# Start-up spread over all eight PSUM banks, ternary weight work moved to VectorE, and slot order changed on VectorE and GpSimd

A Trainium2 kernel in raw Bass, reviewed for correctness before it was run.

## The reference

~~~python
import numpy as np
import jax
import jax.numpy as jnp
def _softmax(x, axis=-1):
    return jax.nn.softmax(x, axis=axis)
def _gelu(x):
    return jax.nn.gelu(x, approximate=True)
def _silu(x):
    return jax.nn.silu(x)
def _sigmoid(x):
    return jax.nn.sigmoid(x)
def _layernorm(x, axis=-1, eps=1e-05):
    m = jnp.mean(x, axis=axis, keepdims=True)
    v = jnp.var(x, axis=axis, keepdims=True)
    return (x - m) / jnp.sqrt(v + eps)
def _scatter_add(tgt, idx, src, axis=0):
    return tgt.at[idx].add(src)
def _segment_sum(src, seg, n):
    return jax.ops.segment_sum(src, seg, n)
kernel_name = 'mk_xattn_ffn_d1_seqx_r2_9a7529'
def setup_inputs(seed: int=0):
    np.random.seed(seed)
    _w = jnp.asarray
    def _rec_inputs():
        import jax
        import jax.numpy as jnp
        _rk = jax.random.key(seed)
        x = -0.0003929 + 0.9999 * jax.random.normal(jax.random.fold_in(_rk, 1), (4, 1024, 512), jnp.float32)
        _lenS = 1024 - jax.random.randint(jax.random.fold_in(_rk, 7), (4,), 0, max(1, 1024 // 4) + 1, jnp.int32)
        _lenS2 = 1024 - jax.random.randint(jax.random.fold_in(_rk, 8), (4,), 0, max(1, 1024 // 4) + 1, jnp.int32)
        _ctx_1024P = jax.random.normal(jax.random.fold_in(_rk, 11), (4, 16, 512), jnp.float32)
        _ctx_1024c = jax.random.dirichlet(jax.random.fold_in(_rk, 511), 0.3 * jnp.ones((16,), jnp.float32), (4, 1024))
        _ctx_1024t = jnp.einsum('bsk,bkd->bsd', _ctx_1024c, _ctx_1024P)
        _ctx_1024t = _ctx_1024t * jax.lax.rsqrt(jnp.mean(jnp.square(_ctx_1024t)) + 1e-12) * 0.953939
        ctx_1024 = 2.81802e-05 + 1.00001 * (_ctx_1024t + 0.3 * jax.random.normal(jax.random.fold_in(_rk, 611), (4, 1024, 512), jnp.float32))
        return (x, ctx_1024)
    x, ctx_1024 = _rec_inputs()
    def _L0_xattn_setup():
        import jax, jax.numpy as jnp
        import numpy as np
        B, L, D = (4, 2048, 512)
        key = jax.random.key(seed)
        k1, k2 = jax.random.split(key)
        Q = jax.random.normal(k1, (B, L, D), dtype=jnp.float32)
        K = jax.random.normal(k2, (B, L, D), dtype=jnp.float32)
        return {'Q': Q, 'K': K}
    _L0_xattn_all = _L0_xattn_setup()
    _L0_xattn_in = {k: v for k, v in _L0_xattn_all.items() if k in ()}
    del _L0_xattn_all
    def _L0_ffn_setup():
        import jax, jax.numpy as jnp
        import numpy as np
        IN_FEATURES = 512
        ACT_BITS = 4
        def _hadamard(size: int) -> np.ndarray:
            h = np.array([[1.0]], dtype=np.float64)
            while h.shape[0] < size:
                h = np.block([[h, h], [h, -h]])
            return (h / np.sqrt(size)).astype(np.float32)
        def _quantize_activations(x, bits=ACT_BITS):
            pos = 2 ** (bits - 1) - 1
            neg = 2 ** (bits - 1)
            scale = jnp.clip(jnp.max(jnp.abs(jax.lax.stop_gradient(x)), axis=-1, keepdims=True), 1e-05) / pos
            q = jnp.clip(jnp.round(x / scale), -neg, pos) * scale
            return x + jax.lax.stop_gradient(q - x)
        def _ternary_quantize_ste(w):
            scale = jnp.clip(jnp.mean(jnp.abs(jax.lax.stop_gradient(w)), axis=1, keepdims=True), 1e-05)
            n = w / scale
            tern = jnp.where(n > 0.5, 1.0, jnp.where(n < -0.5, -1.0, 0.0))
            q = tern * scale
            return w + jax.lax.stop_gradient(q - w)
        key = jax.random.key(seed)
        k1, k2 = jax.random.split(key)
        x = jax.random.normal(k1, (8, 4096, IN_FEATURES), dtype=jnp.float32)
        bound = 1.0 / np.sqrt(IN_FEATURES)
        weight = jax.random.uniform(k2, (512, IN_FEATURES), dtype=jnp.float32, minval=-bound, maxval=bound)
        return {'x': x, 'weight': weight}
    _L0_ffn_all = _L0_ffn_setup()
    _L0_ffn_in = {k: v for k, v in _L0_ffn_all.items() if k in ('weight',)}
    del _L0_ffn_all
    return {'x': x, 'ctx_1024': ctx_1024, 'L0_ffn_weight': _L0_ffn_in['weight']}
def reference(x, ctx_1024, L0_ffn_weight):
    import jax
    import jax.numpy as jnp
    def _L0_xattn_ref(Q, K):
        import jax, jax.numpy as jnp
        import numpy as np
        B, L, D = (4, 2048, 512)
        scores = jnp.einsum('btd,bsd->bts', K, K)
        Lq = Q.shape[1]
        mask = jnp.tril(jnp.ones((Lq, Lq), dtype=scores.dtype))
        scores = scores * mask[None, :, :]
        Q_proj = jnp.einsum('bts,bsd->btd', scores, Q)
        return Q + Q_proj
    def _L0_ffn_ref(x, weight):
        import jax, jax.numpy as jnp
        import numpy as np
        IN_FEATURES = 512
        ACT_BITS = 4
        def _hadamard(size: int) -> np.ndarray:
            h = np.array([[1.0]], dtype=np.float64)
            while h.shape[0] < size:
                h = np.block([[h, h], [h, -h]])
            return (h / np.sqrt(size)).astype(np.float32)
        def _quantize_activations(x, bits=ACT_BITS):
            pos = 2 ** (bits - 1) - 1
            neg = 2 ** (bits - 1)
            scale = jnp.clip(jnp.max(jnp.abs(jax.lax.stop_gradient(x)), axis=-1, keepdims=True), 1e-05) / pos
            q = jnp.clip(jnp.round(x / scale), -neg, pos) * scale
            return x + jax.lax.stop_gradient(q - x)
        def _ternary_quantize_ste(w):
            scale = jnp.clip(jnp.mean(jnp.abs(jax.lax.stop_gradient(w)), axis=1, keepdims=True), 1e-05)
            n = w / scale
            tern = jnp.where(n > 0.5, 1.0, jnp.where(n < -0.5, -1.0, 0.0))
            q = tern * scale
            return w + jax.lax.stop_gradient(q - w)
        H = jnp.asarray(_hadamard(IN_FEATURES))
        xh = x @ H
        xq = _quantize_activations(xh)
        wq = _ternary_quantize_ste(weight)
        return jnp.einsum('bsi,oi->bso', xq, wq)
    x = x + _L0_xattn_ref(_layernorm(x, axis=-1), ctx_1024)
    x = x + _L0_ffn_ref(_layernorm(x, axis=-1), L0_ffn_weight)
    return x
_drawn_inputs = setup_inputs
def setup_inputs(seed=0):
    import zlib
    import numpy as np
    out = dict(_drawn_inputs(seed))
    spreads = {}
    factors = {'L0_ffn_weight': 200.0}
    for name, (base, spread) in spreads.items():
        noise = np.random.default_rng([zlib.crc32(name.encode()), seed]).standard_normal(out[name].shape)
        drawn = base * np.exp(spread * noise) if base else spread * noise
        out[name] = jnp.asarray(drawn.astype(out[name].dtype))
    for name, factor in factors.items():
        out[name] = (out[name] * factor).astype(out[name].dtype)
    return out
~~~

## The kernel before

This version passed the check below.

~~~python
from contextlib import ExitStack
import concourse.bass as bass
from concourse import mybir
ALU = mybir.AluOpType
ACT = mybir.ActivationFunctionType
AX_X = mybir.AxisListType.X
F32 = mybir.dt.float32
F32R = mybir.dt.float32r
BF16 = mybir.dt.bfloat16
P = 128
B, L, D = 4, 1024, 512
NT = L // P
NC = D // P
HALF = L // 2
HT = NT // 2
EPS = 1e-5
QPOS, QNEG = 7.0, -8.0
QMIN = 1e-5
ROUND = 1.5 * 2.0**23
CONSTS = 3 * 16
ITEMS = [("kt", j) for j in range(NT)] + [("s0", j) for j in range(HT)] + [("s1", j) for j in (0, 1, 2, 3, 5, 4, 6, 7)]
NI = len(ITEMS)
SLOTS = NT + 2
FRONT_A = [[(0, 14)], [(0, 15)], [(0, 17)], [(0, 18), (0, 19)], [(1, 0)], [(1, 2)], [(1, 4)], [(1, 6)],
           [(1, 8)], [(1, 10), (1, 11), (1, 12)]]
FRONT_B = [[], [(0, 16)], [], [], [(1, 1)], [(1, 3)], [(1, 5)], [(1, 7)],
           [(1, 9)], [(1, 13)]]
EARLY = 14
AHEAD = 2
def score_span(kind, j):
    low, high = (0, HALF) if kind == "s0" else (HALF, L)
    return max(low, P * j), high
def score_base(kind, j):
    return sum(score_span(kind, i)[1] - score_span(kind, i)[0] for i in range(j))
def has_diagonal(kind, j):
    return kind != "kt" and score_span(kind, j)[0] == P * j
def diagonals_before(b, k):
    return NT * b + sum(has_diagonal(*ITEMS[i]) for i in range(k))
def build(nc, x_in, ctx_in, w_in, ident_in, had_in, mask_in, out):
    with ExitStack() as stack:
        def sb(name, shape, dt=F32):
            return stack.enter_context(nc.sbuf_tensor(name, shape, dt))
        def sem(name):
            return stack.enter_context(nc.semaphore(name))
        def bank(name):
            return stack.enter_context(nc.psum_tensor(name, [P, D], F32))
        ps_item = [bank(f"ps_item{i}") for i in range(2)]
        ps_att = [bank(f"ps_att{i}") for i in range(2)]
        ps_ut = bank("ps_ut")
        ps_had = bank("ps_had")
        ps_qt = bank("ps_qt")
        ps_ffn = bank("ps_ffn")
        ident = sb("ident", [P, P])
        ident_r = sb("ident_r", [P, P], F32R)
        had = sb("had", [P, P])
        had_r = sb("had_r", [P, P], F32R)
        mask = sb("mask", [P, P])
        mean_scales = sb("mean_scales", [P, 2])
        minus_half = sb("minus_half", [P, 1])
        round_up = sb("round_up", [P, 1])
        round_down = sb("round_down", [P, 1])
        eps = sb("eps", [P, 2])
        ones = sb("ones", [P, P])
        w_raw = sb("w_raw", [P, NC, D])
        w_abs = sb("w_abs", [P, NC])
        w_scale = sb("w_scale", [P, NC])
        w_thr = sb("w_thr", [P, NC])
        w_nthr = sb("w_nthr", [P, NC])
        w_above = sb("w_above", [P, NC, D], BF16)
        w_below = sb("w_below", [P, NC, D], BF16)
        w_tern = sb("w_tern", [P, NC, D])
        w_diag = sb("w_diag", [P, NC, P])
        w_t = sb("w_t", [P, NC, D], BF16)
        w_row = sb("w_row", [P, D])
        k_raw = sb("k_raw", [P, NT, D])
        kt_hi = sb("kt_hi", [P, NC, L], F32R)
        kt_lo = sb("kt_lo", [P, NC, L], F32R)
        x_raw = sb("x_raw", [P, NT, D])
        q_hi = sb("q_hi", [P, NT, D], F32R)
        q_lo = sb("q_lo", [P, NT, D], F32R)
        n_half = {"s0": score_base("s0", HT), "s1": score_base("s1", NT)}
        a_hi = {h: sb(f"a_hi_{h}", [P, n], F32R) for h, n in n_half.items()}
        a_lo = {h: sb(f"a_lo_{h}", [P, n], F32R) for h, n in n_half.items()}
        q_full = sb("q_full", [P, 2, D])
        z = sb("z", [P, 4, D])
        pairs = sb("pairs", [P, 2, NC, P])
        u = sb("u", [P, 2, NC, P])
        ut_hi = sb("ut_hi", [P, D], F32R)
        ut_lo = sb("ut_lo", [P, D], F32R)
        junk = sb("junk", [P, D])
        v = sb("v", [P, D])
        qt = sb("qt", [P, NC, P], BF16)
        y = sb("y", [P, 4, D])
        bn = sb("bn", [P, NT, 6])
        mv = sb("mv", [P, NT, 2])
        var_eps = sb("var_eps", [P, NT])
        rstd = sb("rstd", [P, NT])
        z_sum = sb("z_sum", [P, NT])
        z_mean = sb("z_mean", [P, NT, 2])
        z_sq = sb("z_sq", [P, NT])
        z_sq_eps = sb("z_sq_eps", [P, NT])
        z_rstd = sb("z_rstd", [P, NT])
        h_max = sb("h_max", [P, NT])
        h_top = sb("h_top", [P, NT])
        h_inv = sb("h_inv", [P, NT])
        q_inv = sb("q_inv", [P, NT])
        q_scale = sb("q_scale", [P, NT])
        const_in = sem("const_in")
        weight_in = sem("weight_in")
        k_in = [sem(f"k_in{j}") for j in range(NT)]
        x_in_sem = [sem(f"x_in{j}") for j in range(NT)]
        stored = [sem(f"stored{i}") for i in range(4)]
        item_done = sem("item_done")
        att_done = sem("att_done")
        ut_done = sem("ut_done")
        had_done = sem("had_done")
        qt_done = sem("qt_done")
        ffn_done = sem("ffn_done")
        wt_done = sem("wt_done")
        item_hi = sem("item_hi")
        q_hi_done = sem("q_hi_done")
        sq_done = sem("sq_done")
        ut_hi_done = sem("ut_hi_done")
        v_done = sem("v_done")
        qt_copied = sem("qt_copied")
        wt_copied = sem("wt_copied")
        dve_const = sem("dve_const")
        masked = sem("masked")
        item_lo = sem("item_lo")
        bn_done = sem("bn_done")
        mv_done = sem("mv_done")
        q_done = sem("q_done")
        z_done = sem("z_done")
        z_mean_done = sem("z_mean_done")
        u0_done = sem("u0_done")
        ut_lo_done = sem("ut_lo_done")
        max_done = sem("max_done")
        top_done = sem("top_done")
        inv_done = sem("inv_done")
        q_inv_done = sem("q_inv_done")
        clipped = sem("clipped")
        y_scaled = sem("y_scaled")
        w_step = sem("w_step")
        w_row_done = sem("w_row_done")
        w_abs_done = sem("w_abs_done")
        w_cmp = sem("w_cmp")
        w_tern_done = sem("w_tern_done")
        pool_const = sem("pool_const")
        var_eps_done = sem("var_eps_done")
        rstd_done = sem("rstd_done")
        q_lo_done = sem("q_lo_done")
        pairs_done = sem("pairs_done")
        u_done = sem("u_done")
        z_eps_done = sem("z_eps_done")
        z_rstd_done = sem("z_rstd_done")
        y_done = sem("y_done")
        k_rows = ctx_in.rearrange("b (j p) d -> p (b j) d", p=P)
        x_rows = x_in.rearrange("b (j p) d -> p (b j) d", p=P)
        out_rows = out.rearrange("b (j p) d -> p (b j) d", p=P)
        def f32(ap):
            return ap.bitcast(F32)
        def item_parts(k):
            kind, j = ITEMS[k]
            ps = ps_item[k % 2]
            if kind == "kt":
                rows = slice(P * j, P * j + P)
                return ps[:].rearrange("p (c t) -> p c t", c=NC), kt_hi[:, :, rows], kt_lo[:, :, rows]
            first, end = score_span(kind, j)
            at = score_base(kind, j)
            cols = slice(at, at + end - first)
            return ps[:, 0:end - first], a_hi[kind][:, cols], a_lo[kind][:, cols]
        block = stack.enter_context(nc.Block())
        @block.sync
        def _(sp):
            def load_k(b, j):
                sp.dma_start(k_raw[:, j:j + 1, :], k_rows[:, bass.ds(NT * b + j, 1), :]).then_inc(k_in[j], 16)
            def load_x(b, j):
                sp.dma_start(x_raw[:, j:j + 1, :], x_rows[:, bass.ds(NT * b + j, 1), :]).then_inc(x_in_sem[j], 16)
            def batch(b, last):
                for s in range(SLOTS):
                    if not last and s < HT:
                        for j in (2 * s, 2 * s + 1):
                            sp.wait_ge(item_done, NI * b + j + 1)
                            load_k(b + 1, j)
                    if not last and s < NT:
                        sp.wait_ge(z_done, NT * b + s + 1)
                        load_x(b + 1, s)
                    if s >= 3:
                        i = s - 3
                        sp.wait_ge(y_done, NT * b + i + 1)
                        sp.dma_start(out_rows[:, bass.ds(NT * b + i, 1), :], y[:, i % 4:i % 4 + 1, :]).then_inc(
                            stored[i % 4], 16)
                i = NT - 1
                sp.wait_ge(y_done, NT * b + i + 1)
                sp.dma_start(out_rows[:, bass.ds(NT * b + i, 1), :], y[:, i % 4:i % 4 + 1, :]).then_inc(
                    stored[i % 4], 16)
            sp.dma_start(ident[:], ident_in).then_inc(const_in, 16)
            load_k(0, 0)
            load_k(0, 1)
            load_x(0, 0)
            sp.dma_start(had[:], had_in).then_inc(const_in, 16)
            sp.dma_start(mask[:], mask_in).then_inc(const_in, 16)
            for j in range(2, NT):
                load_k(0, j)
            sp.dma_start(w_raw[:], w_in.rearrange("(k p) i -> p k i", p=P)).then_inc(weight_in, 16)
            for j in range(1, NT):
                load_x(0, j)
            with sp.Fori(0, B - 1) as b:
                batch(b, False)
            batch(B - 1, True)
            for i in range(4):
                sp.wait_ge(stored[i], 16 * B * NT // 4)
        @block.tensor
        def _(pe):
            def item(b, k):
                kind, j = ITEMS[k]
                ps = ps_item[k % 2]
                if not (isinstance(b, int) and b == 0 and k < 2):
                    pe.wait_ge(item_lo, NI * b + k - 1)
                if kind == "kt":
                    pe.wait_ge(k_in[j], 16 * b + 16)
                    for c in range(NC):
                        last = nc.tensor.transpose(ps[:, P * c:P * c + P], k_raw[:, j, P * c:P * c + P], ident[:])
                    last.then_inc(item_done, 1)
                    return
                first, end = score_span(kind, j)
                pe.wait_ge(item_lo, NI * b + (HT if kind == "s0" else NT))
                n = end - first
                steps = [(c, l, r) for l, r in ((kt_hi, kt_hi), (kt_hi, kt_lo), (kt_lo, kt_hi)) for c in range(NC)]
                for n_step, (c, l, r) in enumerate(steps):
                    last = nc.tensor.matmul(ps[:, 0:n], l[:, c, P * j:P * j + P], r[:, c, first:end],
                                            start=(n_step == 0), stop=(n_step == len(steps) - 1 and first != P * j))
                if first == P * j:
                    last = nc.tensor.matmul(ps[:, 0:P], ident_r[:], ident_r[:], start=False, stop=True)
                last.then_inc(item_done, 1)
            def attention(b, i, steps):
                kind = "s0" if i < HT else "s1"
                if steps[0] == 0:
                    pe.wait_ge(item_lo, NI * b + max(ITEMS.index((kind, j)) for j in range(i + 1)) + 1)
                    pe.wait_ge(q_lo_done, NT * b + i + 1)
                    pe.wait_ge(q_hi_done, NT * b + i + 1)
                for n in range(*steps):
                    j = n // 3
                    at = score_base(kind, j) + P * i - score_span(kind, j)[0]
                    l, r = ((a_hi, q_hi), (a_hi, q_lo), (a_lo, q_hi))[n % 3]
                    last = nc.tensor.matmul(ps_att[i % 2][:], l[kind][:, at:at + P], r[:, j, :],
                                            start=(n == 0), stop=(n == 3 * i + 2))
                if n == 3 * i + 2:
                    last.then_inc(att_done, 1)
            def transpose_u(b, i):
                pe.wait_ge(u_done, NT * b + i + 1)
                pe.wait_ge(u0_done, NT * b + i + 1)
                for c in range(NC):
                    last = nc.tensor.transpose(ps_ut[:, P * c:P * c + P], u[:, i % 2, c, :], ident[:])
                last.then_inc(ut_done, 1)
            def hadamard(b, i):
                pe.wait_ge(ut_lo_done, NT * b + i + 1)
                for c in range(NC):
                    cols = slice(P * c, P * c + P)
                    nc.tensor.matmul(ps_had[:, cols], ut_hi[:, cols], had_r[:], start=True, stop=False)
                    last = nc.tensor.matmul(ps_had[:, cols], ut_lo[:, cols], had_r[:], start=False, stop=True)
                last.then_inc(had_done, 1)
            def transpose_q(b, i):
                pe.wait_ge(clipped, NT * b + i + 1)
                for c in range(NC):
                    last = nc.tensor.transpose(ps_qt[:, P * c:P * c + P], v[:, P * c:P * c + P], ident[:])
                last.then_inc(qt_done, 1)
            def ffn(b, i):
                pe.wait_ge(qt_copied, NT * b + i + 1)
                pe.wait_ge(y_scaled, NT * b + i)
                for c in range(NC):
                    last = nc.tensor.matmul(ps_ffn[:], qt[:, c, :], w_t[:, c, :], start=(c == 0), stop=(c == NC - 1))
                last.then_inc(ffn_done, 1)
            def front(b, items, last):
                for off, k in items:
                    if not (last and off):
                        item(b + off, k)
            def batch(b, last):
                for s in range(SLOTS):
                    total = 3 * (s + 1)
                    first = total - 7 if HT <= s < NT else total if s == 0 else 0
                    if s == 0:
                        attention(b, s, (0, first))
                    front(b, FRONT_A[s], last)
                    if s and first:
                        attention(b, s, (0, first))
                    if 1 <= s <= NT:
                        transpose_u(b, s - 1)
                    if s >= 2:
                        transpose_q(b, s - 2)
                    front(b, FRONT_B[s], last)
                    if 0 < s < NT:
                        attention(b, s, (first, total))
                    if s >= 2:
                        ffn(b, s - 2)
                    if 1 <= s <= NT:
                        hadamard(b, s - 1)
            pe.wait_ge(const_in, CONSTS)
            for k in range(NT):
                item(0, k)
            pe.wait_ge(dve_const, 2)
            for k in range(NT, EARLY):
                item(0, k)
            for c in range(NC):
                pe.wait_ge(w_tern_done, NC)
                if c >= 2:
                    pe.wait_ge(wt_copied, c - 1)
                for k in range(NC):
                    last = nc.tensor.transpose(ps_att[c % 2][:, P * k:P * k + P], w_tern[:, k, P * c:P * c + P], ident[:])
                last.then_inc(wt_done, 1)
            pe.wait_ge(w_step, NC + 3)
            for k in range(NC):
                last = nc.tensor.matmul(ps_ffn[:, P * k:P * k + P], ones[:], w_diag[:, k, :], start=True, stop=True)
            last.then_inc(wt_done, 1)
            pe.wait_ge(wt_copied, NC)
            with pe.Fori(0, B - 1) as b:
                batch(b, False)
            batch(B - 1, True)
        @block.scalar
        def _(act):
            def item(b, k):
                ps, hi, _ = item_parts(k)
                if has_diagonal(*ITEMS[k]):
                    act.wait_ge(masked, diagonals_before(b, k) + 1)
                else:
                    act.wait_ge(item_done, NI * b + k + 1)
                nc.scalar.copy(hi, ps).then_inc(item_hi, 1)
            def values_hi(b, i):
                act.wait_ge(q_done, NT * b + i + 1)
                nc.scalar.copy(q_hi[:, i, :], q_full[:, i % 2, :]).then_inc(q_hi_done, 1)
            def square(b, i):
                act.wait_ge(z_mean_done, NT * b + i + 1)
                nc.scalar.activation(junk[:], z[:, i % 4, :], ACT.Square, bias=z_mean[:, i, 0:1],
                                     accum_out=z_sq[:, i:i + 1]).then_inc(sq_done, 1)
            def split_u(b, i):
                act.wait_ge(ut_done, NT * b + i + 1)
                nc.scalar.copy(ut_hi[:], ps_ut[:]).then_inc(ut_hi_done, 1)
            def quantise(b, i):
                act.wait_ge(q_inv_done, NT * b + i + 1)
                nc.scalar.activation(v[:], ps_had[:], ACT.Identity, bias=round_up[:],
                                     scale=q_inv[:, i:i + 1]).then_inc(v_done, 1)
            def copy_qt(b, i):
                act.wait_ge(qt_done, NT * b + i + 1)
                nc.scalar.activation(qt[:], ps_qt[:].rearrange("p (c t) -> p c t", c=NC), ACT.Identity,
                                     bias=round_down[:]).then_inc(qt_copied, 1)
            def front(b, items, last):
                for off, k in items:
                    if not (last and off):
                        item(b + off, k)
            def batch(b, last):
                for s in range(SLOTS):
                    if 1 <= s <= NT:
                        square(b, s - 1)
                    if s >= 2:
                        quantise(b, s - 2)
                    front(b, FRONT_A[s], last)
                    if 1 <= s <= NT:
                        split_u(b, s - 1)
                    if s >= 2:
                        copy_qt(b, s - 2)
                    if HT <= s < NT:
                        front(b, FRONT_B[s], last)
                    if s + AHEAD < NT:
                        values_hi(b, s + AHEAD)
                    if s >= NT and not last:
                        values_hi(b + 1, s - NT)
                    if not HT <= s < NT:
                        front(b, FRONT_B[s], last)
            for k in range(4):
                item(0, k)
            values_hi(0, 0)
            for k in range(4, NT):
                item(0, k)
            act.wait_ge(weight_in, 16)
            for k in range(NC):
                nc.scalar.activation(w_above[:, k, :], w_raw[:, k, :], ACT.Abs, accum_out=w_abs[:, k:k + 1]).then_inc(w_abs_done, 1)
            for k in range(NT, EARLY):
                item(0, k)
                if k == NT:
                    values_hi(0, 1)
            for c in range(NC):
                act.wait_ge(wt_done, c + 1)
                nc.scalar.copy(w_t[:, c, :], ps_att[c % 2][:]).then_inc(wt_copied, 1)
            act.wait_ge(pool_const, 5)
            with act.Fori(0, B - 1) as b:
                batch(b, False)
            batch(B - 1, True)
        @block.vector
        def _(dve):
            def item(b, k):
                ps, hi, lo = item_parts(k)
                if has_diagonal(*ITEMS[k]):
                    dve.wait_ge(item_done, NI * b + k + 1)
                    nc.vector.tensor_tensor(ps[:, 0:P], ps[:, 0:P], mask[:], ALU.mult).then_inc(masked, 1)
                dve.wait_ge(item_hi, NI * b + k + 1)
                nc.vector.tensor_tensor(lo, ps, f32(hi), ALU.subtract).then_inc(item_lo, 1)
            def statistics(b, i):
                dve.wait_ge(x_in_sem[i], 16 * b + 16)
                nc.vector.bn_stats(bn[:, i, :], x_raw[:, i, :])
            def mean_variance(i):
                nc.vector.bn_aggr(mv[:, i, :], bn[:, i, :]).then_inc(mv_done, 1)
            def values(b, i):
                dve.wait_ge(rstd_done, NT * b + i + 1)
                nc.vector.tensor_scalar(q_full[:, i % 2, :], x_raw[:, i, :], mv[:, i, 0:1], rstd[:, i:i + 1],
                                        ALU.subtract, ALU.mult).then_inc(q_done, 1)
            def residual(b, i):
                dve.wait_ge(att_done, NT * b + i + 1)
                nc.vector.scalar_tensor_tensor(out=z[:, i % 4, :], in0=ps_att[i % 2][:], scalar=1.0, in1=x_raw[:, i, :],
                                               op0=ALU.mult, op1=ALU.add,
                                               accum_out=z_sum[:, i:i + 1]).then_inc(z_done, 1)
                dve.wait_ge(z_done, NT * b + i + 1)
                nc.vector.tensor_scalar(z_mean[:, i, :], mean_scales[:], z_sum[:, i:i + 1], None,
                                        ALU.mult).then_inc(z_mean_done, 1)
            def first_chunk(b, i):
                dve.wait_ge(pairs_done, 2 * (NT * b + i) + 1)
                dve.wait_ge(z_mean_done, NT * b + i + 1)
                nc.vector.scalar_tensor_tensor(out=u[:, i % 2, 0, :], in0=pairs[:, i % 2, 0, :],
                                               scalar=z_mean[:, i, 1:2], in1=pairs[:, i % 2, 1, :],
                                               op0=ALU.subtract, op1=ALU.add).then_inc(u0_done, 1)
            def split_u(b, i):
                dve.wait_ge(ut_hi_done, NT * b + i + 1)
                nc.vector.tensor_tensor(ut_lo[:], ps_ut[:], f32(ut_hi[:]), ALU.subtract).then_inc(ut_lo_done, 1)
            def row_scale(b, i):
                at = slice(i, i + 1)
                dve.wait_ge(had_done, NT * b + i + 1)
                nc.vector.tensor_reduce(h_max[:, at], ps_had[:], AX_X, ALU.max,
                                        apply_absolute_value=True).then_inc(max_done, 1)
                dve.wait_ge(max_done, NT * b + i + 1)
                dve.wait_ge(z_rstd_done, NT * b + i + 1)
                nc.vector.tensor_scalar(h_top[:, at], h_max[:, at], z_rstd[:, at], QMIN, ALU.mult,
                                        ALU.max).then_inc(top_done, 1)
                dve.wait_ge(top_done, NT * b + i + 1)
                nc.vector.reciprocal(h_inv[:, at], h_top[:, at]).then_inc(inv_done, 1)
                nc.vector.tensor_scalar(q_scale[:, at], h_top[:, at], 1.0 / QPOS, None, ALU.mult)
                dve.wait_ge(inv_done, NT * b + i + 1)
                nc.vector.tensor_scalar(q_inv[:, at], h_inv[:, at], z_rstd[:, at], QPOS, ALU.mult,
                                        ALU.mult).then_inc(q_inv_done, 1)
            def clip(b, i):
                dve.wait_ge(v_done, NT * b + i + 1)
                nc.vector.tensor_scalar(v[:], v[:], ROUND + QNEG, ROUND + QPOS, ALU.max, ALU.min).then_inc(clipped, 1)
            def scale_ffn(b, i):
                dve.wait_ge(ffn_done, NT * b + i + 1)
                dve.wait_ge(stored[i % 4], 16 * (2 * b + i // 4))
                nc.vector.scalar_tensor_tensor(out=y[:, i % 4, :], in0=ps_ffn[:], scalar=q_scale[:, i:i + 1],
                                               in1=w_row[:], op0=ALU.mult, op1=ALU.mult).then_inc(y_scaled, 1)
            def front(b, items, last):
                for off, k in items:
                    if not (last and off):
                        item(b + off, k)
            def batch(b, last):
                for s in range(SLOTS):
                    if s >= 2:
                        row_scale(b, s - 2)
                    if 1 <= s <= NT:
                        first_chunk(b, s - 1)
                    i = s + AHEAD + 1
                    if i < NT:
                        statistics(b, i)
                    elif s < NT and not last:
                        statistics(b + 1, i - NT)
                    if s == 0:
                        residual(b, s)
                    if 2 <= s < SLOTS - 1:
                        clip(b, s - 2)
                    front(b, FRONT_A[s], last)
                    if s == SLOTS - 1:
                        clip(b, s - 2)
                    if 1 <= s <= NT:
                        split_u(b, s - 1)
                    if s + AHEAD < NT:
                        values(b, s + AHEAD)
                    if s >= NT and not last:
                        values(b + 1, s - NT)
                    front(b, FRONT_B[s], last)
                    if 0 < s < NT:
                        residual(b, s)
                    if i < NT or (s < NT and not last):
                        mean_variance(i % NT)
                    if s >= 2:
                        scale_ffn(b, s - 2)
            nc.vector.memset(mean_scales[:, 0:1], -1.0 / D)
            nc.vector.memset(mean_scales[:, 1:2], NC / D)
            nc.vector.memset(ones[:], 1.0)
            dve.wait_ge(const_in, CONSTS)
            nc.vector.tensor_copy(ident_r[:], ident[:]).then_inc(dve_const, 1)
            nc.vector.tensor_copy(had_r[:], had[:]).then_inc(dve_const, 1)
            dve.wait_ge(x_in_sem[0], 16)
            nc.vector.bn_stats(bn[:, 0, :], x_raw[:, 0, :]).then_inc(bn_done, 1)
            dve.wait_ge(bn_done, 1)
            mean_variance(0)
            for k in range(4):
                item(0, k)
            values(0, 0)
            for k in range(4, NT):
                item(0, k)
            for i in range(1, AHEAD + 1):
                dve.wait_ge(x_in_sem[i], 16)
                nc.vector.bn_stats(bn[:, i, :], x_raw[:, i, :]).then_inc(bn_done, 1)
                dve.wait_ge(bn_done, i + 1)
                mean_variance(i)
            dve.wait_ge(w_abs_done, NC)
            nc.vector.tensor_scalar(w_scale[:], w_abs[:], 1.0 / D, QMIN, ALU.mult, ALU.max).then_inc(w_step, 1)
            dve.wait_ge(w_step, 1)
            nc.vector.tensor_scalar(w_thr[:], w_scale[:], 0.5, None, ALU.mult).then_inc(w_step, 1)
            nc.vector.tensor_scalar(w_nthr[:], w_scale[:], -0.5, None, ALU.mult).then_inc(w_step, 1)
            for k in range(NC):
                nc.vector.tensor_scalar(w_diag[:, k, :], ident[:], w_scale[:, k:k + 1], None, ALU.mult).then_inc(w_step, 1)
            for k in range(NT, EARLY):
                item(0, k)
                if k == NT:
                    values(0, 1)
            dve.wait_ge(wt_done, NC + 1)
            nc.vector.tensor_copy(w_row[:], ps_ffn[:]).then_inc(w_row_done, 1)
            dve.wait_ge(w_row_done, 1)
            with dve.Fori(0, B - 1) as b:
                batch(b, False)
            batch(B - 1, True)
        @block.gpsimd
        def _(pool):
            def norm(b, i):
                at = slice(i, i + 1)
                pool.wait_ge(mv_done, NT * b + i + 1)
                nc.gpsimd.tensor_tensor(var_eps[:, at], mv[:, i, 1:2], eps[:, 0:1], ALU.add).then_inc(var_eps_done, 1)
                pool.wait_ge(var_eps_done, NT * b + i + 1)
                nc.gpsimd.tensor_tensor(rstd[:, at], var_eps[:, at], minus_half[:], ALU.pow).then_inc(rstd_done, 1)
            def values_lo(b, i):
                pool.wait_ge(q_hi_done, NT * b + i + 1)
                nc.gpsimd.tensor_tensor(q_lo[:, i, :], q_full[:, i % 2, :], f32(q_hi[:, i, :]),
                                        ALU.subtract).then_inc(q_lo_done, 1)
            def butterflies(b, i):
                r = i % 2
                pool.wait_ge(z_done, NT * b + i + 1)
                lower, upper = z[:, i % 4, 0:2 * P], z[:, i % 4, 2 * P:4 * P]
                p = pairs[:, r, :, :].rearrange("p c t -> p (c t)")
                nc.gpsimd.tensor_tensor(p[:, 0:2 * P], lower, upper, ALU.add).then_inc(pairs_done, 1)
                nc.gpsimd.tensor_tensor(p[:, 2 * P:4 * P], lower, upper, ALU.subtract).then_inc(pairs_done, 1)
                pool.wait_ge(pairs_done, 2 * (NT * b + i) + 2)
                nc.gpsimd.tensor_tensor(u[:, r, 2, :], pairs[:, r, 2, :], pairs[:, r, 3, :], ALU.add)
                both = pairs[:, r, :, :].rearrange("p (g h) t -> p g h t", h=2)
                to = u[:, r, :, :].rearrange("p (g h) t -> p g h t", h=2)
                nc.gpsimd.tensor_tensor(to[:, :, 1, :], both[:, :, 0, :], both[:, :, 1, :], ALU.subtract).then_inc(u_done, 1)
            def norm_z(b, i):
                at = slice(i, i + 1)
                pool.wait_ge(sq_done, NT * b + i + 1)
                nc.gpsimd.tensor_tensor(z_sq_eps[:, at], z_sq[:, at], eps[:, 1:2], ALU.add).then_inc(z_eps_done, 1)
                pool.wait_ge(z_eps_done, NT * b + i + 1)
                nc.gpsimd.tensor_tensor(z_rstd[:, at], z_sq_eps[:, at], minus_half[:], ALU.pow).then_inc(z_rstd_done, 1)
            def add_z(b, i):
                pool.wait_ge(y_scaled, NT * b + i + 1)
                nc.gpsimd.tensor_tensor(y[:, i % 4, :], y[:, i % 4, :], z[:, i % 4, :], ALU.add).then_inc(y_done, 1)
            def batch(b, last):
                for s in range(SLOTS):
                    if 1 <= s <= NT:
                        butterflies(b, s - 1)
                        norm_z(b, s - 1)
                    if s + AHEAD < NT:
                        norm(b, s + AHEAD)
                        values_lo(b, s + AHEAD)
                    if s >= NT and not last:
                        norm(b + 1, s - NT)
                        values_lo(b + 1, s - NT)
                    if s >= 3:
                        add_z(b, s - 3)
                add_z(b, NT - 1)
            nc.gpsimd.memset(minus_half[:], -0.5).then_inc(pool_const, 1)
            nc.gpsimd.memset(round_up[:], ROUND).then_inc(pool_const, 1)
            nc.gpsimd.memset(round_down[:], -ROUND).then_inc(pool_const, 1)
            nc.gpsimd.memset(eps[:, 0:1], EPS).then_inc(pool_const, 1)
            nc.gpsimd.memset(eps[:, 1:2], D * EPS).then_inc(pool_const, 1)
            pool.wait_ge(pool_const, 5)
            norm(0, 0)
            values_lo(0, 0)
            norm(0, 1)
            pool.wait_ge(w_step, 3)
            for k in range(NC):
                nc.gpsimd.tensor_scalar(w_above[:, k, :], w_raw[:, k, :], w_thr[:, k:k + 1], None, ALU.is_gt).then_inc(w_cmp, 1)
                nc.gpsimd.tensor_scalar(w_below[:, k, :], w_raw[:, k, :], w_nthr[:, k:k + 1], None, ALU.is_lt).then_inc(w_cmp, 1)
                pool.wait_ge(w_cmp, 2 * k + 2)
                nc.gpsimd.tensor_tensor(w_tern[:, k, :], w_above[:, k, :], w_below[:, k, :], ALU.subtract).then_inc(w_tern_done, 1)
            values_lo(0, 1)
            with pool.Fori(0, B - 1) as b:
                batch(b, False)
            batch(B - 1, True)
def kernel(x, ctx_1024, L0_ffn_weight):
    import numpy as np
    import concourse.bacc as bacc
    from concourse import mybir as mb
    from concourse.bass_utils import run_bass_kernel_spmd
    had = np.ones((1, 1), np.float32)
    while had.shape[0] < P:
        had = np.block([[had, had], [had, -had]])
    arrays = {
        "x_dram": np.ascontiguousarray(x),
        "ctx_dram": np.ascontiguousarray(ctx_1024),
        "weight_dram": np.ascontiguousarray(L0_ffn_weight),
        "ident_dram": np.eye(P, dtype=np.float32),
        "had_dram": np.ascontiguousarray(had, dtype=np.float32),
        "mask_dram": np.triu(np.ones((P, P), np.float32)),
    }
    nc = bacc.Bacc("TRN2", target_bir_lowering=False, num_devices=1)
    args = [nc.dram_tensor(n, a.shape, mb.dt.from_np(a.dtype), kind="ExternalInput").ap() for n, a in arrays.items()]
    out = nc.dram_tensor("out_dram", (B, L, D), mb.dt.float32, kind="ExternalOutput").ap()
    build(nc, *args, out)
    r = run_bass_kernel_spmd(nc, [arrays], core_ids=[0])
    return r.results[0]["out_dram"]
~~~

## The change

The change shortens the start of the kernel. The first eight K transposes of batch 0 each get their own PSUM bank, the loads are reordered so that they arrive as needed, and the ternary weight comparison moves from GpSimd to VectorE, interleaved with the first score tiles. In steady state GpSimd produces `q_lo` one slot later, with an explicit `q_lo_done` wait protecting `q_full`, and VectorE runs the first residual of each batch at the head of slot 0.

~~~diff
--- before.py
+++ after.py
@@ -16,9 +16,9 @@
 EPS = 1e-5
 QPOS, QNEG = 7.0, -8.0
 QMIN = 1e-5
 ROUND = 1.5 * 2.0**23
-CONSTS = 3 * 16
+CONSTS = 2 * 16
 ITEMS = [("kt", j) for j in range(NT)] + [("s0", j) for j in range(HT)] + [("s1", j) for j in (0, 1, 2, 3, 5, 4, 6, 7)]
 NI = len(ITEMS)
 SLOTS = NT + 2
 FRONT_A = [[(0, 14)], [(0, 15)], [(0, 17)], [(0, 18), (0, 19)], [(1, 0)], [(1, 2)], [(1, 4)], [(1, 6)],
@@ -105,8 +105,9 @@
         h_inv = sb("h_inv", [P, NT])
         q_inv = sb("q_inv", [P, NT])
         q_scale = sb("q_scale", [P, NT])
         const_in = sem("const_in")
+        ident_in_sem = sem("ident_in_sem")
         weight_in = sem("weight_in")
         k_in = [sem(f"k_in{j}") for j in range(NT)]
         x_in_sem = [sem(f"x_in{j}") for j in range(NT)]
         stored = [sem(f"stored{i}") for i in range(4)]
@@ -140,8 +141,9 @@
         q_inv_done = sem("q_inv_done")
         clipped = sem("clipped")
         y_scaled = sem("y_scaled")
         w_step = sem("w_step")
+        w_row_sum = sem("w_row_sum")
         w_row_done = sem("w_row_done")
         w_abs_done = sem("w_abs_done")
         w_cmp = sem("w_cmp")
         w_tern_done = sem("w_tern_done")
@@ -158,11 +160,14 @@
         x_rows = x_in.rearrange("b (j p) d -> p (b j) d", p=P)
         out_rows = out.rearrange("b (j p) d -> p (b j) d", p=P)
         def f32(ap):
             return ap.bitcast(F32)
-        def item_parts(k):
+        first_banks = ps_item + ps_att + [ps_ut, ps_had, ps_qt, ps_ffn]
+        def is_first(b, k):
+            return isinstance(b, int) and b == 0 and k < NT
+        def item_parts(b, k):
             kind, j = ITEMS[k]
-            ps = ps_item[k % 2]
+            ps = first_banks[k] if is_first(b, k) else ps_item[k % 2]
             if kind == "kt":
                 rows = slice(P * j, P * j + P)
                 return ps[:].rearrange("p (c t) -> p c t", c=NC), kt_hi[:, :, rows], kt_lo[:, :, rows]
             first, end = score_span(kind, j)
@@ -193,18 +198,20 @@
                 i = NT - 1
                 sp.wait_ge(y_done, NT * b + i + 1)
                 sp.dma_start(out_rows[:, bass.ds(NT * b + i, 1), :], y[:, i % 4:i % 4 + 1, :]).then_inc(
                     stored[i % 4], 16)
-            sp.dma_start(ident[:], ident_in).then_inc(const_in, 16)
             load_k(0, 0)
-            load_k(0, 1)
+            sp.dma_start(ident[:], ident_in).then_inc(ident_in_sem, 16)
+            for j in range(1, HT):
+                load_k(0, j)
             load_x(0, 0)
+            for j in range(HT, NT):
+                load_k(0, j)
             sp.dma_start(had[:], had_in).then_inc(const_in, 16)
             sp.dma_start(mask[:], mask_in).then_inc(const_in, 16)
+            load_x(0, 1)
+            sp.dma_start(w_raw[:], w_in.rearrange("(k p) i -> p k i", p=P)).then_inc(weight_in, 16)
             for j in range(2, NT):
-                load_k(0, j)
-            sp.dma_start(w_raw[:], w_in.rearrange("(k p) i -> p k i", p=P)).then_inc(weight_in, 16)
-            for j in range(1, NT):
                 load_x(0, j)
             with sp.Fori(0, B - 1) as b:
                 batch(b, False)
             batch(B - 1, True)
@@ -213,10 +220,10 @@
         @block.tensor
         def _(pe):
             def item(b, k):
                 kind, j = ITEMS[k]
-                ps = ps_item[k % 2]
-                if not (isinstance(b, int) and b == 0 and k < 2):
+                ps = first_banks[k] if is_first(b, k) else ps_item[k % 2]
+                if not is_first(b, k):
                     pe.wait_ge(item_lo, NI * b + k - 1)
                 if kind == "kt":
                     pe.wait_ge(k_in[j], 16 * b + 16)
                     for c in range(NC):
@@ -294,33 +301,37 @@
                     if s >= 2:
                         ffn(b, s - 2)
                     if 1 <= s <= NT:
                         hadamard(b, s - 1)
-            pe.wait_ge(const_in, CONSTS)
+            pe.wait_ge(ident_in_sem, 16)
             for k in range(NT):
                 item(0, k)
             pe.wait_ge(dve_const, 2)
-            for k in range(NT, EARLY):
+            for k in range(NT, NT + HT):
                 item(0, k)
             for c in range(NC):
-                pe.wait_ge(w_tern_done, NC)
-                if c >= 2:
-                    pe.wait_ge(wt_copied, c - 1)
+                if c == 0:
+                    pe.wait_ge(w_tern_done, NC)
+                else:
+                    pe.wait_ge(wt_copied, c)
                 for k in range(NC):
-                    last = nc.tensor.transpose(ps_att[c % 2][:, P * k:P * k + P], w_tern[:, k, P * c:P * c + P], ident[:])
+                    last = nc.tensor.transpose(ps_att[1][:, P * k:P * k + P], w_tern[:, k, P * c:P * c + P], ident[:])
                 last.then_inc(wt_done, 1)
-            pe.wait_ge(w_step, NC + 3)
-            for k in range(NC):
-                last = nc.tensor.matmul(ps_ffn[:, P * k:P * k + P], ones[:], w_diag[:, k, :], start=True, stop=True)
-            last.then_inc(wt_done, 1)
+                if c == 0:
+                    pe.wait_ge(w_step, NC + 3)
+                    for k in range(NC):
+                        last = nc.tensor.matmul(ps_ffn[:, P * k:P * k + P], ones[:], w_diag[:, k, :], start=True, stop=True)
+                    last.then_inc(w_row_sum, 1)
+                if c in (1, 2):
+                    item(0, NT + HT + c - 1)
             pe.wait_ge(wt_copied, NC)
             with pe.Fori(0, B - 1) as b:
                 batch(b, False)
             batch(B - 1, True)
         @block.scalar
         def _(act):
             def item(b, k):
-                ps, hi, _ = item_parts(k)
+                ps, hi, _ = item_parts(b, k)
                 if has_diagonal(*ITEMS[k]):
                     act.wait_ge(masked, diagonals_before(b, k) + 1)
                 else:
                     act.wait_ge(item_done, NI * b + k + 1)
@@ -365,31 +376,31 @@
                     if s >= NT and not last:
                         values_hi(b + 1, s - NT)
                     if not HT <= s < NT:
                         front(b, FRONT_B[s], last)
-            for k in range(4):
+            for k in range(NT):
                 item(0, k)
             values_hi(0, 0)
-            for k in range(4, NT):
-                item(0, k)
             act.wait_ge(weight_in, 16)
             for k in range(NC):
                 nc.scalar.activation(w_above[:, k, :], w_raw[:, k, :], ACT.Abs, accum_out=w_abs[:, k:k + 1]).then_inc(w_abs_done, 1)
-            for k in range(NT, EARLY):
+            for k in range(NT, NT + HT):
                 item(0, k)
                 if k == NT:
                     values_hi(0, 1)
             for c in range(NC):
                 act.wait_ge(wt_done, c + 1)
-                nc.scalar.copy(w_t[:, c, :], ps_att[c % 2][:]).then_inc(wt_copied, 1)
+                nc.scalar.copy(w_t[:, c, :], ps_att[1][:]).then_inc(wt_copied, 1)
+                if c in (1, 2):
+                    item(0, NT + HT + c - 1)
             act.wait_ge(pool_const, 5)
             with act.Fori(0, B - 1) as b:
                 batch(b, False)
             batch(B - 1, True)
         @block.vector
         def _(dve):
             def item(b, k):
-                ps, hi, lo = item_parts(k)
+                ps, hi, lo = item_parts(b, k)
                 if has_diagonal(*ITEMS[k]):
                     dve.wait_ge(item_done, NI * b + k + 1)
                     nc.vector.tensor_tensor(ps[:, 0:P], ps[:, 0:P], mask[:], ALU.mult).then_inc(masked, 1)
                 dve.wait_ge(item_hi, NI * b + k + 1)
@@ -400,8 +411,10 @@
             def mean_variance(i):
                 nc.vector.bn_aggr(mv[:, i, :], bn[:, i, :]).then_inc(mv_done, 1)
             def values(b, i):
                 dve.wait_ge(rstd_done, NT * b + i + 1)
+                if not (isinstance(b, int) and b == 0 and i < 2):
+                    dve.wait_ge(q_lo_done, NT * b + i - 1)
                 nc.vector.tensor_scalar(q_full[:, i % 2, :], x_raw[:, i, :], mv[:, i, 0:1], rstd[:, i:i + 1],
                                         ALU.subtract, ALU.mult).then_inc(q_done, 1)
             def residual(b, i):
                 dve.wait_ge(att_done, NT * b + i + 1)
@@ -448,8 +461,10 @@
                     if not (last and off):
                         item(b + off, k)
             def batch(b, last):
                 for s in range(SLOTS):
+                    if s == 0:
+                        residual(b, s)
                     if s >= 2:
                         row_scale(b, s - 2)
                     if 1 <= s <= NT:
                         first_chunk(b, s - 1)
@@ -457,10 +472,8 @@
                     if i < NT:
                         statistics(b, i)
                     elif s < NT and not last:
                         statistics(b + 1, i - NT)
-                    if s == 0:
-                        residual(b, s)
                     if 2 <= s < SLOTS - 1:
                         clip(b, s - 2)
                     front(b, FRONT_A[s], last)
                     if s == SLOTS - 1:
@@ -480,20 +493,21 @@
                         scale_ffn(b, s - 2)
             nc.vector.memset(mean_scales[:, 0:1], -1.0 / D)
             nc.vector.memset(mean_scales[:, 1:2], NC / D)
             nc.vector.memset(ones[:], 1.0)
-            dve.wait_ge(const_in, CONSTS)
-            nc.vector.tensor_copy(ident_r[:], ident[:]).then_inc(dve_const, 1)
-            nc.vector.tensor_copy(had_r[:], had[:]).then_inc(dve_const, 1)
+            for k in range(4):
+                item(0, k)
             dve.wait_ge(x_in_sem[0], 16)
             nc.vector.bn_stats(bn[:, 0, :], x_raw[:, 0, :]).then_inc(bn_done, 1)
             dve.wait_ge(bn_done, 1)
             mean_variance(0)
-            for k in range(4):
-                item(0, k)
-            values(0, 0)
             for k in range(4, NT):
                 item(0, k)
+            dve.wait_ge(ident_in_sem, 16)
+            dve.wait_ge(const_in, CONSTS)
+            nc.vector.tensor_copy(ident_r[:], ident[:]).then_inc(dve_const, 1)
+            nc.vector.tensor_copy(had_r[:], had[:]).then_inc(dve_const, 1)
+            values(0, 0)
             for i in range(1, AHEAD + 1):
                 dve.wait_ge(x_in_sem[i], 16)
                 nc.vector.bn_stats(bn[:, i, :], x_raw[:, i, :]).then_inc(bn_done, 1)
                 dve.wait_ge(bn_done, i + 1)
@@ -504,13 +518,21 @@
             nc.vector.tensor_scalar(w_thr[:], w_scale[:], 0.5, None, ALU.mult).then_inc(w_step, 1)
             nc.vector.tensor_scalar(w_nthr[:], w_scale[:], -0.5, None, ALU.mult).then_inc(w_step, 1)
             for k in range(NC):
                 nc.vector.tensor_scalar(w_diag[:, k, :], ident[:], w_scale[:, k:k + 1], None, ALU.mult).then_inc(w_step, 1)
-            for k in range(NT, EARLY):
+            dve.wait_ge(w_step, 3)
+            for k in range(NC):
+                nc.vector.tensor_scalar(w_below[:, k, :], w_raw[:, k, :], w_nthr[:, k:k + 1], None, ALU.is_lt).then_inc(w_cmp, 1)
+            for k in range(NC):
+                item(0, NT + k)
+                if k == 0:
+                    values(0, 1)
+                dve.wait_ge(w_cmp, k + 1)
+                nc.vector.scalar_tensor_tensor(out=w_tern[:, k, :], in0=w_raw[:, k, :], scalar=w_thr[:, k:k + 1],
+                                               in1=w_below[:, k, :], op0=ALU.is_gt, op1=ALU.subtract).then_inc(w_tern_done, 1)
+            for k in range(NT + NC, EARLY):
                 item(0, k)
-                if k == NT:
-                    values(0, 1)
-            dve.wait_ge(wt_done, NC + 1)
+            dve.wait_ge(w_row_sum, 1)
             nc.vector.tensor_copy(w_row[:], ps_ffn[:]).then_inc(w_row_done, 1)
             dve.wait_ge(w_row_done, 1)
             with dve.Fori(0, B - 1) as b:
                 batch(b, False)
@@ -554,12 +576,14 @@
                         butterflies(b, s - 1)
                         norm_z(b, s - 1)
                     if s + AHEAD < NT:
                         norm(b, s + AHEAD)
-                        values_lo(b, s + AHEAD)
                     if s >= NT and not last:
                         norm(b + 1, s - NT)
-                        values_lo(b + 1, s - NT)
+                    if s + 1 < NT:
+                        values_lo(b, s + 1)
+                    if s == SLOTS - 1 and not last:
+                        values_lo(b + 1, 0)
                     if s >= 3:
                         add_z(b, s - 3)
                 add_z(b, NT - 1)
             nc.gpsimd.memset(minus_half[:], -0.5).then_inc(pool_const, 1)
@@ -570,15 +594,8 @@
             pool.wait_ge(pool_const, 5)
             norm(0, 0)
             values_lo(0, 0)
             norm(0, 1)
-            pool.wait_ge(w_step, 3)
-            for k in range(NC):
-                nc.gpsimd.tensor_scalar(w_above[:, k, :], w_raw[:, k, :], w_thr[:, k:k + 1], None, ALU.is_gt).then_inc(w_cmp, 1)
-                nc.gpsimd.tensor_scalar(w_below[:, k, :], w_raw[:, k, :], w_nthr[:, k:k + 1], None, ALU.is_lt).then_inc(w_cmp, 1)
-                pool.wait_ge(w_cmp, 2 * k + 2)
-                nc.gpsimd.tensor_tensor(w_tern[:, k, :], w_above[:, k, :], w_below[:, k, :], ALU.subtract).then_inc(w_tern_done, 1)
-            values_lo(0, 1)
             with pool.Fori(0, B - 1) as b:
                 batch(b, False)
             batch(B - 1, True)
 def kernel(x, ctx_1024, L0_ffn_weight):
~~~

## The check

The check is the build for the chip, then a run in the instruction-level simulator with its race detector on. The run must end, and the outputs must be finite and agree with the reference within bounds. The ways it can end:

A. it passes
B. a data race: two accesses to the same memory (SBUF, PSUM or DRAM) that nothing orders, a PSUM bank conflict among them
C. a semaphore race: a wait that different increments can meet, or an increment or clear that is not ordered with a wait and can change what the wait sees
D. deadlock or hang: instructions wait on each other for ever, whether the build finds the cycle, the simulator stops, or the run times out
E. NaN or inf turns up in an output or on the way
F. wrong values: finite, but they differ from the reference by more than the check allows
G. a read of memory that was never written or still holds another tile's data, or an access out of bounds
H. the build refuses the kernel: no space, an operand or instruction that the hardware rules do not allow, or a check of the builder such as low-precision accumulation
I. the chip stops the program with an error

## The review, before the run

**PSUM in the preamble.** `first_banks[k]` gives items 0..7 separate banks, so dropping the PE wait is sound.
- Item 8 reuses `ps_item[0]` after `item_lo >= 7`, and item 9 reuses `ps_item[1]` after `item_lo >= 8`. Both are later than items 0 and 1 need.
- Before the weight transposes write `ps_att[1]` (item 3) and the `w_diag` matmuls write `ps_ffn` (item 7), PE has passed `item_lo >= 10`.
- Single-buffered `ps_att[1]` is guarded by `pe.wait_ge(wt_copied, c)`.
- PE and ACT interleave copies and items 12 and 13 in the same order, so there is no cycle.

**Constants.** `ident` has its own semaphore, waited on by PE and DVE. `const_in` gets 2 × 16 and is waited at 32. The mask is first used at item 8, after that wait.

**Weights.**
- `w_step` reaches 1 + 2 + 4 = 7, which matches `NC + 3`.
- DVE waits `w_step >= 3` before `w_below` and `w_cmp >= k + 1` before `w_tern`.
- `w_raw` is ordered through `w_abs_done`.
- `(w > thr) - (w < -thr)` is unchanged arithmetic.

**q_full and q_lo.**
- GpSimd issues `values_lo` in index order: (0,0) first, 1..7 in slots 0..6, the next batch's 0 in slot 9. The count is therefore 8b+i+1.
- `values(b, i)` waits for 8b+i-1, which is `values_lo(i-2)`, the last reader of that half.
- `attention(b, i)` needs the `values_lo` of GpSimd slot i-1, whose inputs all come from earlier slots. No deadlock was found.

**z reuse.** `residual(b,0)` overwrites `z[0]`, last read by `add_z(4)` in GpSimd slot 7. `att_done` depends on the `q_lo_done` from slot 9, so this holds. For s ≥ 1, `first_chunk` waits on `pairs_done` from GpSimd slot s, after `add_z(s-4)`.

**bn on VectorE, the least trusted place.** `statistics` issues `nc.vector.bn_stats(bn[:, i, :], x_raw[:, i, :])` with no increment. `mean_variance` later reads `bn[:, i, :]` on the same engine with no wait of its own.

In the old code a `residual` always stood between them. Its `dve.wait_ge(z_done, NT * b + i + 1)` waits on an increment from a DVE instruction issued after `bn_stats`, so it also proved `bn_stats` complete. Slots 1..7 keep that order. Slot 0 now runs `residual(b, 0)` before `statistics(b, 3)`.

After `bn_stats` for tile 3, the slot 0 waits are:
- `item_hi >= 20b+15` for item 14. This is `("s1", 2)`, which has no diagonal, so there is no `masked` round trip. ACT depends only on PE, and PE only on `item_lo >= 20b+13`, all earlier than `bn_stats`.
- `rstd_done >= 8b+3`, which comes from `mv_done` of tile 2, earlier.
- `q_lo_done >= 8b+1`, which comes from `values_lo(b,0)`, earlier.

`FRONT_B[0]` is empty, and `mean_variance(3)` follows. No semaphore path joins the write of `bn[:, 3, :]` to its read. Only program order remains, with the item 14 subtract and `values(b,2)` in between.

The Trainium skill's VectorE page says the drain does not make a same-engine read-after-write safe. It also records that one intervening op removed the stale read on the chip, so values may well be right. A detector that follows semaphores would still report the pair. The rest of the kernel puts a semaphore path on every such pair, even distant ones such as `z_mean_done` in `first_chunk`, which suggests that it must.

**Others.** Semaphore waits use increments from one in-order engine or a full DMA total. Shapes, SBUF sizes and dtypes show no fault.

Chances: A 0.22, B 0.68, C 0.02, D 0.03, E 0.01, F 0.01, G 0.01, H 0.02, I 0.00.

Forecast: B

## The result

The version failed with a data race.

~~~text
RaceCondition: Single-core race (core 0)
READ(bn) without proper synchronization with prior op WRITE(bn) which is DVE instruction #50, but this READ is only synchronized with DVE instructions through #48.
Prior Instruction I-1927 : DVE BNStats wait:S[x_in3]>=R[DVE_tmp_1924] out=[dt.float32@bn_set+18:[[48, 128], [1, 6]]] in=[dt.float32@x_raw_set+1536:[[4096, 128], [1, 512]]] 
Current Instruction I-1939 : DVE BNStatsAggregate out=[dt.float32@mv_set+6:[[16, 128], [1, 2]]] in=[dt.float32@bn_set+18:[[48, 128], [1, 6]]]  update:S[mv_done]++1
~~~

## The repair

A later version passed the same check. Against the failing version:

~~~diff
--- before.py
+++ after.py
@@ -462,16 +462,17 @@
                         item(b + off, k)
             def batch(b, last):
                 for s in range(SLOTS):
+                    i = s + AHEAD + 1
                     if s == 0:
+                        statistics(b, i)
                         residual(b, s)
                     if s >= 2:
                         row_scale(b, s - 2)
                     if 1 <= s <= NT:
                         first_chunk(b, s - 1)
-                    i = s + AHEAD + 1
-                    if i < NT:
+                    if 0 < s and i < NT:
                         statistics(b, i)
-                    elif s < NT and not last:
+                    elif 0 < s < NT and not last:
                         statistics(b + 1, i - NT)
                     if 2 <= s < SLOTS - 1:
                         clip(b, s - 2)
~~~

## Which parts matter

Each of these was run through the same check:

- only the part of the repair at lines 465 to 466 (from `if s == 0:`) of the failing version: failed with a data race, as before
- only the part of the repair at lines 471 to 474 (from `i = s + AHEAD + 1`) of the failing version: failed with a data race ("RaceCondition: Single-core race (core 0) / WRITE(mv) without proper synchronization with prior op READ(mv) which is DVE instruction #51, but this WRITE is only synchronized with DVE instructions through #48. / Prior Instruction I-1932 : DVE TensorScalarPtr wait:S[q_lo_done]>=R[DVE_tmp_1916] out=[dt.float32@q_full_set:[[1024, 128], [1, 512]]] in=[dt.float32@x_raw_set+1024:[[4096, 128], [1, 512]], dt.float32@mv_set+4:[[16, 128], [1, 1]], dt.float32@rstd_set+2:[[8, 128], [1, 1]]] op0=AluOpType.subtract reverse0=False op1=AluOpType.mult reverse1=False apply_")

## Why

**The fault.** `statistics` issues `nc.vector.bn_stats(bn[:, i, :], x_raw[:, i, :])` with no increment. `mean_variance` later reads the same slice in `nc.vector.bn_aggr(mv[:, i, :], bn[:, i, :])` with no wait. Both run on VectorE, so the pair was ordered only by whatever stood between them.

In the version before, that was `residual`. It issues the `z` instruction, then runs `dve.wait_ge(z_done, NT * b + i + 1)`. The increment comes from a VectorE instruction issued after `bn_stats`, so meeting the wait also showed that `bn_stats` had finished. The change moved `if s == 0: residual(b, s)` to the head of the slot, ahead of `statistics(b, i)`. In slot 0 the wait now comes before the write it used to cover.

**The numbers.** VectorE's instructions before the loop are:
- 3 memsets;
- items 0 to 3, which make 4;
- one `bn_stats` and `bn_aggr` pair, 2;
- items 4 to 7, 4;
- 2 constant copies;
- `values(0, 0)`, 1;
- two more statistics pairs, 4;
- `w_scale`, `w_thr` and `w_nthr`, 3;
- `w_diag`, 4;
- `w_below`, 4;
- items 8 to 11 with their mask multiplies, 8;
- `values(0, 1)`, 1;
- `w_tern`, 4;
- items 12 and 13, 2;
- the `w_row` copy, 1.

That is 47. In the first loop trip, #48 is the `z` instruction of `residual(b, 0)`, #49 is `z_mean`, #50 is `bn_stats` for tile 3, #51 is the subtract of item 14, #52 is `values(b, 2)` and #53 is `bn_aggr`. This fits the message: a write at #50, a reader synchronised through #48, and `bn_set+18`, which is tile 3 at six elements per tile.

No wait after #50 raises that mark. The `item_hi` wait of item 14 goes back through ACT and PE to `item_lo >= 13`, the subtract of item 12. `rstd_done` goes back to the `bn_aggr` of tile 2. `q_lo_done >= 1` goes back to `values(0, 0)`. All of these precede #48.

**The repair.** It calls `statistics(b, i)` before `residual(b, s)` when `s == 0`, and adds `0 < s` to the old call so that slot 0 does not issue it twice. `row_scale` and `first_chunk` do not run in slot 0, so this restores the order of the version that passed. It is a cure: the `z_done` wait is again a real semaphore path from the write to the read.

**The parts.** The first part alone leaves the old call in place. A second `bn_stats` of tile 3 then follows `residual`, and the race is the same.

The second part alone takes away the assignment of `i` in `batch` without the new one. The name then resolves to the `i` left at 2 by `for i in range(1, AHEAD + 1):` in the enclosing function, so slot 0 runs `mean_variance(2)` right after `values(b, 2)`. The message agrees: the earlier read is at `mv_set+4`, tile 2, and is #51 now that slot 0 has no `bn_stats`. That race belongs to the half-applied edit and is not a second fault of the change. The resolution of `i` is read from the code; the writing instruction is cut from the message.

Nothing else in the change is touched by the repair, and the repaired version passed. The bank spread, the load order, the ternary work on VectorE and the later `values_lo` are therefore not part of this failure.

**Not settled.** No run shows whether the failing version's values would have been wrong. Giving `bn_stats` its own increment and `mean_variance` a wait, as the preamble does with `bn_done`, should also serve; not run.

## On a chip

Harm is possible in principle but looks unlikely here. The Trainium skill's page "VectorE: DVE Perf Modes" says the drain does not make a same-engine read-after-write safe without a semaphore, yet in its measurement one intervening VectorE instruction removed the stale read, and here two stand between. That measurement was made with other instructions, and no chip run of this kernel is shown.

## The review in hindsight

The review named the cause and the letter. The step that decided it was asking what had ordered `bn_stats` before `bn_aggr` in the old code, and finding that the `z_done` wait in `residual` "also proved `bn_stats` complete". It then noticed that "Slot 0 now runs `residual(b, 0)` before `statistics(b, 3)`" and followed each remaining wait of the slot back to its source.

It found that item 14 has no diagonal and so no `masked` round trip, and that `rstd_done` and `q_lo_done` lead to earlier work. Each of those claims agrees with the message, which puts the last synchronised instruction at #48.

It also kept apart what the checker would say and what the chip might do. No real flaw shows. Counting the preamble would also have given the instruction numbers, but the conclusion did not need them.

## What to carry to other kernels

When an instruction is moved within one engine's stream, list the waits that move with it, and look for pairs on the same engine that those waits covered by accident. A write without an increment and a read without a wait of its own, both on VectorE as here, depend on another wait between them that covers the write, or on an explicit drain, so check every slot in which the order changed. Following each remaining wait back to the last instruction it proves complete, with numbers, shows whether the pair is still ordered. A repair that moves a call must also remove the old call.
